# A change to a kernel

A Trainium2 kernel in raw Bass. Each change is traced through the code before it is run; then its result is given, and at the end why.

## The inputs

From the reference program:

~~~python
kernel_name = 'mk_conv_attn_hybrid_d2_conv_nchw128_r4_a0959e'
~~~

The reference program's inputs, by name, type and shape:

~~~text
x: float32 [32, 32, 16, 25]
L0_conv_A_learned: float32 [25, 25]
L0_conv_A_flat: float32 [25, 25]
L0_conv_A_intra: float32 [25, 25]
L0_conv_A_inter: float32 [25, 25]
L0_conv_Wgc: float32 [32, 32]
L0_conv_bn_gc: float32 [4, 32]
L0_conv_Wb1: float32 [8, 32]
L0_conv_bn_b1: float32 [4, 8]
L0_conv_Wt1: float32 [8, 8, 5]
L0_conv_bn_t1: float32 [4, 8]
L0_conv_Wb2: float32 [8, 32]
L0_conv_bn_b2: float32 [4, 8]
L0_conv_Wt2: float32 [8, 8, 5]
L0_conv_bn_t2: float32 [4, 8]
L0_conv_Wb3: float32 [8, 32]
L0_conv_bn_b3: float32 [4, 8]
L0_conv_bn_p3: float32 [4, 8]
L0_conv_Wb4: float32 [8, 32]
L0_conv_bn_b4: float32 [4, 8]
L1_attn_rotation_params: float32 [1024]
L1_attn_entangle_params: float32 [1024]
L1_attn_Wq: float32 [32, 32]
L1_attn_Wk: float32 [32, 32]
L1_attn_Wv: float32 [32, 32]
L1_ffn_W: float32 [32, 32]
L1_ffn_V: float32 [32, 32]
L1_ffn_gamma: float32 [32]
L1_ffn_beta: float32 [32]
~~~

## The kernel

This version passes the check below. Parts that the changes do not touch are left out, as marked.

~~~python
from contextlib import ExitStack
import numpy as np
import concourse.bass as bass
from concourse import mybir
F32 = mybir.dt.float32
BF16 = mybir.dt.bfloat16
I32 = mybir.dt.int32
ALU = mybir.AluOpType
ACT = mybir.ActivationFunctionType
B, C, T, V = 32, 32, 16, 25
N = T * V
NB = 4
G = B // NB
PAIRS = G // 2
P = NB * C
BR, CB, K = 4, C // 4, 5
CH = C // 2
TT, MT = 4, 100
OUTER = (-2, -1, 1, 2)
PAD = 4 * V
# ... lines 21 to 32 stand in the diff
UNITS = (TILES + 1) // 2
ADDS = NB * (FULL - 1)
PROB = TILES * N
RB = 8
TWO_ONES = float(np.frombuffer(np.uint32(0x3F803F80).tobytes(), np.float32)[0])
ARENA = 12600
MEET = (2.0 ** -18) ** 2
COLUMNS = {}
def _place(at, *entries):
    for name, width in entries:
        COLUMNS[name] = (at, width)
        at += width
    return at
LATE_W = _place(0, ("center", P), ("mean", P), ("wT", P), ("w", P), ("vT", P), ("avg4", P), ("tail_ones", P),
                ("mix", P), ("branch", P), ("taps", 2 * P), ("middle", P), ("rotT", P), ("wqT", P), ("entT", P),
                ("wkT", P), ("wvT", P), ("sel", C))
ALL_W = _place(LATE_W, ("al", MT), ("alT", MT), ("intraT", MT), ("interT", MT), ("flatT", MT), ("ident", P),
               ("bn_g", 3), ("bn_b", 3), ("bn_m", 3), ("bn_v", 3), ("keep", 3), ("pass", 3), ("not_first", 1),
               ("third", 1), ("gamma", 1), ("beta", 1), ("eps", 1), ("ones", C))
def build(nc, x_tok, x, consts, out):
    with ExitStack() as ctx:
        def sb(name, shape, dt=F32):
            return ctx.enter_context(nc.sbuf_tensor(name, shape, dt))
        def sem(name):
            return ctx.enter_context(nc.semaphore(name))
        cst = sb("cst", [P, ALL_W])
        def c_(name, rows=P):
            o, w = COLUMNS[name]
            return cst[0:rows, o:o + w]
# ... lines 62 to 68 stand in the diff
        arena = sb("arena", [P, ARENA])
        vb = sb("vb", [P, 2, 4 * P])
        prep = sb("prep", [P, 2 * P + 5 * MT])
        small = sb("small", [P, 64])
        stat = sb("stat", [P, G, 6])
        wc = sb("wc", [P, P])
        flag = sb("flag", [1, 1], I32)
        ps = ctx.enter_context(nc.psum_tensor("ps", [P, 8, 512], F32))
        sq = [sb(f"sq{h}", [P, N])[:, :] for h in range(2)]
        aq = prep[:, 0:2 * P].rearrange("p (k n) -> p k n", k=2)
        mlo = prep[0:MT, 2 * P:2 * P + 2 * MT].rearrange("p (k n) -> p k n", k=2)
        t2, ia, dd = (prep[0:MT, 2 * P + n * MT:2 * P + n * MT + MT] for n in (2, 3, 4))
        cut = [0]
        def piece(width, dt=F32):
            a = arena[:, cut[0]:cut[0] + width]
            cut[0] += width
            return a if dt == F32 else a.bitcast(dt)
        xks = piece(2 * TT * P).rearrange("p (g n) -> p g n", g=2)
        xk = [xks[:, h, :] for h in range(2)]
        y0 = [piece(N) for _ in range(2)]
        y4 = [piece(N) for _ in range(2)]
        zp = [piece(N + 2 * PAD) for _ in range(2)]
        tap_in = [[piece(N) for _ in range(2)] for _ in range(2)]
        mx, ts = y0, y4
        at_1 = max(cut[0], PROB)
        cut[0] = at_1
        rstd = [piece(N) for _ in range(2)]
        xl = [piece(N) for _ in range(2)]
        rk = [piece(N) for _ in range(2)]
        rq = [piece(N) for _ in range(2)]
        kp, qp = ([piece(3 * N // 2, BF16).rearrange("p (s n) -> p s n", n=N) for _ in range(2)]
                  for _ in range(2))
        es = piece(N)
        ep = piece(3 * N // 2, BF16).rearrange("p (s n) -> p s n", n=N)
        sqk, sqq = sq, rstd
        assert max(cut[0], at_1 + PROB + N) <= ARENA
        prob = [arena[:, o:o + PROB].rearrange("p (k n) -> p k n", k=TILES) for o in (0, at_1)]
        rden = arena[:, at_1 + PROB:at_1 + PROB + N]
        psum = sb("psum", [P, 2, NB, N])
        nrm, sq2 = sq
        rs2 = prep[:, 0:N]
        dk, dq = (nc.dram_tensor(name, [G, P, 3 * N], BF16, kind="Internal").ap() for name in ("dk", "dq"))
        de = nc.dram_tensor("de", [PAIRS, P, N], BF16, kind="Internal").ap()
        def col(n, w=1, rows=P):
            return small[0:rows, n:n + w]
# ... lines 114 to 121 stand in the diff
        early_in, late_in, x_tok_in, x_in, one_rows, e_stored, out_done = (
            sem(n) for n in ("early_in", "late_in", "x_tok_in", "x_in", "one_rows",
                             "e_stored", "out_done"))
        kq_stored = [sem("kq_stored0"), sem("kq_stored1")]
        operands_in = [sem("operands_in0"), sem("operands_in1")]
        zeroed, abs_done, dve_c, act_c, pe_c, mlo_ready, prep_done, bn_ready = (
            sem(n) for n in ("zeroed", "abs_done", "dve_c", "act_c", "pe_c", "mlo_ready", "prep_done", "bn_ready"))
        (v_mixed, y0_ready, mixed, y_ready, branched, zp_ready, mx_ready, u_ready, u_act, pooled, tapped, ts_ready,
         t0_ready) = (
            sem(n) for n in ("v_mixed", "y0_ready", "mixed", "y_ready", "branched", "zp_ready", "mx_ready",
                             "u_ready", "u_act", "pooled", "tapped", "ts_ready", "t0_ready"))
        (centered, sq_ready, var_done, ln_ready, rstd_ready, xl_ready, kq_done, k1_ready, q1_ready, rk_ready,
         rq_ready, seconds, parts_ready, v_done, v_ready, e_done, es_ready, e_step, e_ready) = (
            sem(n) for n in ("centered", "sq_ready", "var_done", "ln_ready", "rstd_ready", "xl_ready", "kq_done",
                             "k1_ready", "q1_ready", "rk_ready", "rq_ready", "seconds", "parts_ready", "v_done",
                             "v_ready", "e_done", "es_ready", "e_step", "e_ready"))
        (s_done, e1_done, p_ready, part_sum, psum_used, sums_done, vb_ready, pv_done, rden_ready, nrm_ready,
         t1_ready) = (
            sem(n) for n in ("s_done", "e1_done", "p_ready", "part_sum", "psum_used", "sums_done", "vb_ready",
                             "pv_done", "rden_ready", "nrm_ready", "t1_ready"))
        wc_done, wc_ready, centered2, sq2_ready, var2_done, ln2_ready, rs2_ready, wx_done, u2_ready, stat_ready = (
            sem(n) for n in ("wc_done", "wc_ready", "centered2", "sq2_ready", "var2_done", "ln2_ready", "rs2_ready",
                             "wx_done", "u2_ready", "stat_ready"))
# ... lines 145 to 177 stand in the diff
            return 2 * u, min(2 * u + 2, TILES)
        def slot(par, u):
            return (par * UNITS + u) % 2
        ACT_TAPS = (2, 3)
        def tap_input(par, j, k):
            o = PAD + V * OUTER[k] * (j + 1)
            return tap_in[par][j][C * k:C * k + C, :], zp[par][C * j:C * j + C, o:o + N]
        def at(t, g):
            return t[:, bass.ds(g, 1), :].rearrange("p o n -> p (o n)")
        block = ctx.enter_context(nc.Block())
        @block.sync
        def _(sp):
            sp.dma_start(cst[:, LATE_W:], consts[:, LATE_W:]).then_inc(early_in, 16)
            def load_tokens(i):
                sp.dma_start(xks[0:MT], x_tok[2 * i:2 * i + 2].rearrange("g p n -> p g n")).then_inc(x_tok_in, 16)
            def store(i):
                for par in range(2):
                    g = 2 * i + par
                    sp.wait_ge(parts_ready, 2 * g + 2)
                    kpp, qpp = kp[par], qp[par]
                    for scratch, parts in ((dk, kpp), (dq, qpp)):
                        sp.dma_start(scratch[bass.ds(g, 1)].rearrange("o p (s n) -> (o p) s n", n=N),
                                     parts).then_inc(kq_stored[par], 16)
            def store_e(i):
                sp.wait_ge(e_ready, i + 1 + CREDIT1)
                sp.dma_start(de[bass.ds(i, 1)].rearrange("o p n -> p (o n)"), ep[:, 2, :]).then_inc(e_stored, 16)
            def load_operands(i, par):
                g = 2 * i + par
                sp.wait_ge(kq_stored[par], 32 * i + 32 + CREDIT_DMA)
                sp.wait_ge(e_stored, 16 * i + 16 + CREDIT_DMA)
                for dst, scratch, parts in ((ka, dk, (0, 0, 1, 1)), (qa, dq, (1, 2, 1, 2)),
                                            (kb, dk, (0, 2)), (qb, dq, (0, 1))):
                    for s, part in enumerate(parts):
                        sp.dma_start(dst[par][C * s:C * s + C, :, :],
# ... lines 212 to 214 left out
                for h, (dst, row) in enumerate(((kb, 2 * C), (qb, 2 * C + 3))):
                    sp.dma_start(dst[par][row:row + 3, :, :], rows[par, h, 0:3]).then_inc(operands_in[par], 16)
            load_tokens(0)
            sp.dma_start(cst[:, 0:LATE_W], consts[:, 0:LATE_W]).then_inc(late_in, 16)
            sp.dma_start(t0[:, :, :], x.rearrange("g p n -> p g n")).then_inc(x_in, 16)
            for s in (*kq_stored, e_stored):
                sp.sem_inc(s, CREDIT_DMA)
            sp.wait_ge(zeroed, 8)
            for h in range(2):
                sp.dma_start(kb[h][67:70, :, :], qb[h][64:67, :, :]).then_inc(one_rows, 16)
            sp.wait_ge(one_rows, 32)
            for i in range(PAIRS - 1):
                sp.wait_ge(v_mixed, 2 * i + 2)
                load_tokens(i + 1)
            def load_next(i, par):
                sp.wait_ge(s_done, UNITS * (2 * i + par - 1))
                load_operands(i, par)
            for i in range(PAIRS - 1):
                store(i)
                store_e(i)
                if i < 2:
                    load_operands(0, i)
            store(PAIRS - 1)
            load_next(1, 0)
            store_e(PAIRS - 1)
            load_next(1, 1)
            for i in range(2, PAIRS):
# ... lines 242 to 253 stand in the diff
                store_output(2)
        @block.gpsimd
        def _(pool):
            fills = [(zp[h][:, o:o + PAD], 0.0) for h in range(2) for o in (0, PAD + N)]
            fills += [(t[h][64:96, :, :].rearrange("p b n -> p (b n)").bitcast(F32), v)
                      for t, v in ((kb, 0.0), (qb, TWO_ONES)) for h in range(2)]
            for n, (t, v) in enumerate(fills):
                if n:
                    pool.wait_ge(zeroed, n)
                nc.gpsimd.memset(t, v).then_inc(zeroed, 1)
            pool.wait_ge(zeroed, len(fills))
            pool.wait_ge(early_in, 16)
            def square_parts(i):
                a, b, f = (ep[:, s, :] for s in range(3))
                pool.wait_ge(es_ready, 2 * i + 2 + CREDIT)
                pool.wait_ge(e_stored, 16 * i + CREDIT_DMA)
                nc.gpsimd.tensor_tensor(a, es, c_("not_first").to_broadcast([P, N]), ALU.mult).then_inc(e_step, 1)
                pool.wait_ge(e_step, 3 * i + 1)
                nc.gpsimd.tensor_tensor(es, es, a, ALU.add).then_inc(e_step, 1)
                pool.wait_ge(e_step, 3 * i + 2)
                nc.gpsimd.tensor_tensor(b, es, c_("third").to_broadcast([P, N]), ALU.mult).then_inc(e_step, 1)
                pool.wait_ge(e_step, 3 * i + 3)
                nc.gpsimd.tensor_tensor(f, es, b, ALU.add).then_inc(e_ready, 1)
            def values(g, par):
                nc.gpsimd.tensor_copy(vb[:, par, 0:P * FULL],
                                      vst[:, bass.ds(g, 1), 0:P * FULL].rearrange("p o n -> p (o n)"))
                nc.gpsimd.tensor_tensor(
                    vb[:, par, P * FULL:].rearrange("p (b c) -> p b c", b=NB),
                    vst[:, bass.ds(g, 1), P * FULL:].to_broadcast([P, NB, C]),
                    c_("tail_ones").rearrange("p (b c) -> p b c", b=NB), ALU.mult).then_inc(vb_ready, 1)
# ... lines 284 to 294 left out
        def _(act):
# ... lines 296 to 299 left out
            nc.scalar.activation(bn_ln, c_("bn_v"), ACT.Ln, bias=c_("eps")).then_inc(act_c, 1)
            act.wait_ge(act_c, 1)
            nc.scalar.activation(bn_r, bn_ln, ACT.Exp, scale=-0.5).then_inc(act_c, 1)
# ... lines 303 to 305 left out
            nc.scalar.activation(dcol, dln, ACT.Exp, scale=-0.5).then_inc(act_c, 1)
            act.wait_ge(bn_ready, 1)
            def y_relu(i):
                for par in range(2):
                    act.wait_ge(mixed, 2 * i + par + 1)
                    nc.scalar.activation(y4[par], ps[:, 2 * par + 1, 0:N], ACT.Relu, bias=bn_h2[:, S_GC:S_GC + 1],
                                         scale=bn_s2[:, S_GC:S_GC + 1]).then_inc(y_ready, 1)
            def z_part(par, lo, hi, f):
                return nc.scalar.activation(zp[par][lo:hi, PAD:PAD + N], ps[lo:hi, 2 * par, 0:N], f,
                                            bias=bn_h2[lo:hi, S_Z:S_Z + 1], scale=bn_s2[lo:hi, S_Z:S_Z + 1])
# ... lines 316 to 325 left out
            def t_relu(i):
                for par in range(2):
                    g = 2 * i + par
                    act.wait_ge(ts_ready, g + 1)
                    nc.scalar.activation(at(t0, g), ts[par], ACT.Relu,
                                         bias=bn_h2[:, S_POST:S_POST + 1]).then_inc(t0_ready, 1)
# ... lines 332 to 335 left out
            def inverse_roots(i):
                for par in range(2):
                    act.wait_ge(var_done, 2 * i + par + 1)
                    nc.scalar.activation(rstd[par], ps[:, 5 + 2 * par, 0:N], ACT.Ln,
                                         bias=c_("eps")).then_inc(ln_ready, 1)
                for par in range(2):
                    act.wait_ge(ln_ready, 2 * i + par + 1)
                    nc.scalar.activation(rstd[par], rstd[par], ACT.Exp, scale=-0.5).then_inc(rstd_ready, 1)
# ... lines 344 to 356 left out
            def e_copies(i):
                for par in range(2):
                    act.wait_ge(e_done, 2 * i + par + 1)
                    act.wait_ge(e_ready, i + 1)
                    lo, hi = 2 * C * par, 2 * C * (par + 1)
                    nc.scalar.copy(es[lo:hi], ps[lo:hi, 5 + 2 * par, 0:N]).then_inc(es_ready, 1)
            def v_and_squares(i):
                for par in range(2):
# ... lines 365 to 369 left out
                    lo, hi = 2 * C * par, 2 * C * (par + 1)
                    nc.scalar.copy(es[lo:hi], ps[lo:hi, 5 + 2 * par, 0:N]).then_inc(es_ready, 1)
# ... lines 372 to 383 left out
            def inner(g, par, u):
                act.wait_ge(s_done, UNITS * g + u + 1)
                lo, hi = tiles(u)
                o = 2 * slot(par, u)
                nc.scalar.activation(prob[par][:, lo:hi, :], ps[:, o:o + hi - lo, 0:N], ACT.Exp,
                                     scale=2.0).then_inc(e1_done, 1)
            def outer(g, par, u):
                act.wait_ge(e1_done, UNITS * g + u + 1)
                lo, hi = tiles(u)
                p = prob[par][:, lo:hi, :]
                nc.scalar.activation(p, p, ACT.Exp).then_inc(p_ready, 1)
            def norm2(g, step, banks=NORM_BANKS):
# ... lines 396 to 398 left out
                elif step == 1:
# ... lines 400 to 402 left out
                    nc.scalar.activation(rs2, ps[:, banks[0], 0:N], ACT.Ln, bias=c_("eps")).then_inc(ln2_ready, 1)
                else:
                    act.wait_ge(ln2_ready, g + 1)
                    nc.scalar.activation(rs2, rs2, ACT.Exp, scale=-0.5).then_inc(rs2_ready, 1)
            def last_reciprocals():
# ... lines 408 to 411 left out
                nc.scalar.activation(rden, rden, ACT.Exp, scale=-1.0).then_inc(rden_ready, 1)
# ... lines 413 to 430 left out
                        norm2(g - 2, 0)
            for step, first, end in ((squares, 0, 2), (inverse_roots, 2, 3), (kq_firsts, 3, 5),
                                     (v_and_squares, 5, UNITS)):
                step(PAIRS - 1)
                for u in range(first, end):
                    inner(0, 0, u)
                    if u:
                        outer(0, 0, u - 1)
            for g in range(1, G):
                weights(g, g % 2)
            outer(G - 1, 1, UNITS - 1)
            for step in range(1, 3):
                norm2(G - 3, step)
            norm2(G - 2, 0, LAST_BANKS[G - 2])
            last_reciprocals()
            for step in range(1, 3):
                norm2(G - 2, step, LAST_BANKS[G - 2])
            for step in range(3):
                norm2(G - 1, step, LAST_BANKS[G - 1])
            act.wait_ge(bn_c, 3)
            nc.scalar.activation(lnv, nvar, ACT.Ln, bias=c_("eps"), scale=-1.0).then_inc(bn_act, 1)
            act.wait_ge(bn_act, 1)
# ... lines 453 to 470 stand in the diff
            steps(L - SKIP)
            act.wait_ge(flag_ok, 1)
            with act.If(act.value_load(flag[0:1, 0:1], min_val=0, max_val=1) != 0):
                with act.Fori(0, NC - 1) as k:
                    steps(2 * L - SKIP + L * k)
        @block.vector
        def _(dve):
            count = [0]
            def link(ins, s=dve_c, c=count):
                c[0] += 1
                ins.then_inc(s, 1)
                dve.wait_ge(s, c[0])
            dve.wait_ge(early_in, 16)
            dve.wait_ge(abs_done, 1)
            link(nc.vector.tensor_scalar(dmax, rowsum, 1e-6, None, ALU.max))
            dve.wait_ge(act_c, 4)
            link(nc.vector.tensor_scalar(dd, c_("ident", MT)[:, 0:MT], dcol, None, ALU.mult))
            link(nc.vector.tensor_tensor(bn_s, bn_r, c_("bn_g"), ALU.mult))
            link(nc.vector.tensor_tensor(bn_ms, bn_s, c_("bn_m"), ALU.mult))
            link(nc.vector.tensor_tensor(bn_h, c_("bn_b"), bn_ms, ALU.subtract))
            dve.wait_ge(pe_c, 1)
            link(nc.vector.scalar_tensor_tensor(out=ia, in0=ps[0:MT, 2, 0:MT], scalar=dcol,
                                                in1=c_("ident", MT)[:, 0:MT], op0=ALU.mult, op1=ALU.add))
            link(nc.vector.tensor_tensor(bn_h2, bn_h, c_("keep"), ALU.mult))
            link(nc.vector.tensor_tensor(bn_s, bn_s, c_("keep"), ALU.mult))
            link(nc.vector.tensor_tensor(bn_s2, bn_s, c_("pass"), ALU.add))
# ... lines 497 to 522 left out
            def add_x(i):
                for par in range(2):
                    dve.wait_ge(tapped, 2 * i + par + 1)
                    nc.vector.scalar_tensor_tensor(out=ts[par], in0=ps[:, 2 * par + 1, 0:N],
                                                   scalar=bn_s2[:, S_POST:S_POST + 1], in1=at(t0, 2 * i + par),
                                                   op0=ALU.mult, op1=ALU.add).then_inc(ts_ready, 1)
            def norm(i):
                for par in range(2):
                    g = 2 * i + par
                    dve.wait_ge(rstd_ready, g + 1)
                    nc.vector.tensor_tensor(xl[par], ps[:, 4 + 2 * par, 0:N], rstd[par],
                                            ALU.mult).then_inc(xl_ready, 1)
# ... lines 535 to 543 left out
            def parts(i, pars=(0, 1)):
                for par in pars:
                    g = 2 * i + par
                    for n, (r, p, slots) in enumerate(((rk, kp, K_AT), (rq, qp, Q_AT))):
                        dve.wait_ge((rk_ready, rq_ready)[n], g + 1)
                        nc.vector.tensor_copy(p[par][:, slots[1], :], r[par]).then_inc(seconds, 1)
                    for n, (r, p, slots) in enumerate(((rk, kp, K_AT), (rq, qp, Q_AT))):
# ... lines 551 to 575 left out
            def add_tiles(g, par, u):
                dve.wait_ge(p_ready, UNITS * g + u + 1)
                for t in range(*tiles(u)):
# ... lines 579 to 582 left out
                    if k == 1:
                        a = prob[par][:, t - 1, :]
                    else:
                        a = dst
                        dve.wait_ge(part_sum, ADDS * g + (FULL - 1) * b + k - 1)
                    nc.vector.tensor_tensor(dst, a, prob[par][:, t, :], ALU.add).then_inc(part_sum, 1)
            def reciprocals(g, first=False):
                dve.wait_ge(sums_done, g + 1)
                if first:
                    for h in range(2):
                        dve.wait_ge(kq_stored[h], 32 * PAIRS + CREDIT_DMA)
                else:
                    dve.wait_ge(nrm_ready, g)
                nc.vector.reciprocal(rden, ps[:, 5, 0:N]).then_inc(rden_ready, 1)
            def quotient(g, first=False):
                dve.wait_ge(pv_done, g + 1)
                dve.wait_ge(rden_ready, g + 1)
                if not first:
                    dve.wait_ge(t1_ready, g)
                nc.vector.tensor_tensor(nrm, ps[:, 4, 0:N], rden, ALU.mult).then_inc(nrm_ready, 1)
            def residual(g):
                dve.wait_ge(nrm_ready, g + 1)
                nc.vector.tensor_tensor(at(t0, g), at(t0, g), nrm, ALU.add).then_inc(t1_ready, 1)
# ... lines 606 to 617 stand in the diff
                    dve.wait_ge(psum_used, g - 1)
                for u in range(UNITS - 1):
                    add_tiles(g, par, u)
                    if since > 2 and u == 0:
                        project2(g - 3)
                    if since > 0 and u == 2:
                        reciprocals(g - 1, first=since == 1)
                    if since > 2 and u == 2 and g < G - 1:
                        stats(g - 3)
                    if since > 0 and u == (4 if g < G - 1 else 2):
                        quotient(g - 1, first=since == 1)
                        residual(g - 1)
            for g in range(G):
                attend(g, g % 2)
            project2(G - 3)
            stats(G - 4)
            stats(G - 3)
            quotient(G - 1)
            residual(G - 1)
            project2(G - 2, LAST_BANKS[G - 2])
            stats(G - 2)
            project2(G - 1, LAST_BANKS[G - 1])
            stats(G - 1)
            bc = [0]
            def blink(ins):
                link(ins, bn_c, bc)
            dve.wait_ge(stat_ready, G)
            blink(nc.vector.bn_aggr(mv, stat[:, :, :].rearrange("p g s -> p (g s)")))
            blink(nc.vector.scalar_tensor_tensor(out=mv[:, 1:2], in0=mv[:, 0:1], scalar=mv[:, 0:1], in1=mv[:, 1:2],
                                                 op0=ALU.mult, op1=ALU.add))
            nc.vector.memset(yb[:, 0, :, :], 0.0)
            dve.wait_ge(bn_pe, 1)
            nc.vector.tensor_scalar(tot, ps[:, SMALL_BANK, 0:2], -1.0, None, ALU.mult).then_inc(bn_pe, 1)
            dve.wait_ge(bn_pe, 2)
            blink(nc.vector.scalar_tensor_tensor(out=nvar, in0=tot[:, 0:1], scalar=tot[:, 0:1], in1=tot[:, 1:2],
                                                 op0=ALU.mult, op1=ALU.add))
            dve.wait_ge(bn_act, 2)
# ... lines 655 to 702 stand in the diff
            dve.wait_ge(cmp_c, 2)
            nc.vector.tensor_tensor(ys, yd, yd, ALU.mult).then_inc(cmp_c, 1)
            dve.wait_ge(cmp_c, 3)
            nc.vector.tensor_scalar(yd, ys, MEET, None, ALU.is_le, ALU.add, accum_out=okc).then_inc(cmp_c, 1)
            dve.wait_ge(cmp_pe, 1)
            nc.vector.tensor_scalar(flag[0:1, 0:1], ps[0:1, SMALL_BANK, 0:1], float(P * COLS), None,
                                    ALU.not_equal).then_inc(flag_ok, 1)
# ... lines 710 to 723 stand in the diff
            mm_ = nc.tensor.matmul
            for s in (v_ready, es_ready):
                pe.sem_inc(s, CREDIT)
            pe.sem_inc(e_ready, CREDIT1)
            def warm():
                mm_(ps[0:PAD, 4, 0:PAD], zp[0][:, 0:PAD], zp[0][:, 0:PAD], start=True, stop=True)
            pe.wait_ge(zeroed, 1)
            for _ in range(WARM_FIRST):
                warm()
            pe.wait_ge(dve_c, 2)
            mm_(ps[0:MT, 2, 0:MT], t2, dd, start=True, stop=True).then_inc(pe_c, 1)
            for _ in range(WARM):
                warm()
            pe.wait_ge(dve_c, 6)
            mm_(ps[0:MT, 2, 0:MT], c_("intraT", MT), ia, start=True, stop=True).then_inc(pe_c, 1)
            mm_(ps[0:MT, 3, 0:MT], c_("interT", MT), ia, start=True, stop=True).then_inc(pe_c, 1)
            for _ in range(WARM):
                warm()
            pe.wait_ge(dve_c, 10)
            mm_(ps[0:MT, 0, 0:MT], c_("flatT", MT), t2, start=True, stop=True).then_inc(pe_c, 1)
            for _ in range(WARM):
                warm()
            pe.wait_ge(mlo_ready, 1)
            def mix_v(i):
                pe.wait_ge(x_tok_in, 16 * i + 16)
                for par in range(2):
# ... lines 750 to 753 left out
                    for tt in range(TT):
                        for h in range(2):
                            o = P * tt + NB * CH * h
                            last = mm_(ps[NB * CH * h:NB * CH * (h + 1), 2 * par, MT * tt:MT * tt + MT],
# ... lines 758 to 760 left out
            def mix_c(i):
                for par in range(2):
# ... lines 763 to 765 left out
                    mm_(ps[:, 2 * par + 1, 0:N], c_("mix"), y0[par], start=True, stop=True).then_inc(mixed, 1)
            def branches(i):
                for par in range(2):
                    pe.wait_ge(y_ready, 2 * i + par + 1)
                    mm_(ps[:, 2 * par, 0:N], c_("branch"), y4[par], start=True, stop=True).then_inc(branched, 1)
            def taps(i, pars=(0, 1)):
                for par in pars:
                    o = COLUMNS["taps"][0]
                    for j in range(2):
# ... lines 775 to 777 left out
                        mm_(ps[:, 2 * par + 1, 0:N], cst[:, o + P * j:o + P * j + P], tap_in[par][j],
# ... lines 779 to 781 left out
                    mm_(ps[:, 2 * par + 1, 0:N], c_("middle"), zp[par][:, PAD:PAD + N],
                        start=False, stop=True).then_inc(tapped, 1)
            def center(i):
                for par in range(2):
# ... lines 786 to 789 left out
                    mm_(ps[:, 4 + 2 * par, 0:N], c_("center"), at(t0, g), start=True, stop=True).then_inc(centered, 1)
            def variance(i):
                for par in range(2):
# ... lines 793 to 795 left out
                    mm_(ps[:, 5 + 2 * par, 0:N], c_("mean"), sq[par], start=True, stop=True).then_inc(var_done, 1)
            def project_kq(i):
                for par in range(2):
                    pe.wait_ge(xl_ready, 2 * i + par + 1)
                    mm_(ps[:, 4 + 2 * par, 0:N], aq[:, 1, :], xl[par], start=True, stop=True)
                    mm_(ps[:, 5 + 2 * par, 0:N], aq[:, 0, :], xl[par], start=True, stop=True).then_inc(kq_done, 1)
            def value_products(g, bank):
                for k in range(FULL):
                    mm_(ps[:, bank, P * k:P * k + P], xl[g % 2][:, P * k:P * k + P], c_("wvT"),
                        start=True, stop=True, skip_group_check=True)
                for b in range(NB):
                    last = mm_(ps[C * b:C * b + C, bank, P * FULL:P * FULL + C], xl[g % 2][:, N - C:N],
# ... lines 808 to 812 left out
            def entropies(i):
                pe.wait_ge(rq_ready, 2 * i + 2)
                for par in range(2):
                    for n, s in enumerate((sqk, sqq)):
                        o = 2 * C * par + C * n
                        last = mm_(ps[o:o + C, 5 + 2 * par, 0:N], c_("sel"), s[par], start=True, stop=True,
                                   skip_group_check=True)
                    last.then_inc(e_done, 1)
            def project_v(i):
                for par in range(2):
# ... lines 823 to 826 left out
                    for n, s in enumerate((sqk, sqq)):
                        o = 2 * C * par + C * n
                        last = mm_(ps[o:o + C, 5 + 2 * par, 0:N], c_("sel"), s[par], start=True, stop=True,
# ... lines 830 to 834 left out
            mm_(ps[:, 6, 0:P], c_("rotT"), c_("wqT"), start=True, stop=True).then_inc(pe_c, 1)
            mm_(ps[:, 7, 0:P], c_("entT"), c_("wkT"), start=True, stop=True).then_inc(pe_c, 1)
            mm_(ps[:, 5, 0:P], c_("center"), c_("wT"), start=True, stop=True).then_inc(wc_done, 1)
# ... lines 838 to 851 left out
            def scores(g, par, u):
                if u >= 2 or not isinstance(g, int) or g > 0:
                    pe.wait_ge(e1_done, UNITS * g + u - 1)
                for t in range(*tiles(u)):
# ... lines 856 to 860 left out
                    for row, b, o, keys in blocks:
                        for kk, qq, rows, first in ((ka, qa, P, True), (kb, qb, 96, False)):
                            last = mm_(ps[row:row + keys, bank, 0:N],
# ... lines 864 to 866 left out
            def sums(g, par, first):
# ... lines 868 to 870 left out
                for b in range(NB):
                    last = mm_(ps[C * b:C * b + C, 5, 0:N], c_("ones"), psum[:, par, b, :], start=True, stop=False,
                               skip_group_check=True)
                last.then_inc(psum_used, 1)
            def tail_sums(g, par):
                pe.wait_ge(p_ready, UNITS * (g + 1))
                mm_(ps[:, 5, 0:N], c_("tail_ones"), prob[par][:, TILES - 1, :], start=False, stop=True,
                    skip_group_check=True).then_inc(sums_done, 1)
            def products(g, par, k, first):
# ... lines 880 to 884 left out
                if k == FULL:
                    mm_(ps[:, 4, 0:N], vb[:, par, P * k:P * k + P], prob[par][:, TILES - 1, :], start=False, stop=True,
                        skip_group_check=True).then_inc(pv_done, 1)
                    return
                for b in range(NB):
                    mm_(ps[C * b:C * b + C, 4, 0:N], vb[:, par, P * k + C * b:P * k + C * b + C],
                        prob[par][:, FULL * b + k, :], start=(k == 0), stop=False, skip_group_check=True)
            def center2(g, banks=NORM_BANKS):
# ... lines 893 to 897 left out
                mm_(ps[:, banks[0], 0:N], c_("center"), t0[:, g, :], start=True, stop=True).then_inc(centered2, 1)
            def project2(g, banks=NORM_BANKS):
# ... lines 900 to 902 left out
                mm_(ps[:, banks[1], 0:N], wc[:, :], t0[:, g, :], start=True, stop=True).then_inc(wx_done, 1)
            def variance2(g, banks=NORM_BANKS):
                pe.wait_ge(sq2_ready, g + 1)
                mm_(ps[:, banks[0], 0:N], c_("mean"), sq2, start=True, stop=True).then_inc(var2_done, 1)
            PRODUCTS_AT = (1, 2, 4, 5)
            def attend(g, par):
                since = g if isinstance(g, int) else G
                for u in range(UNITS):
                    scores(g, par, u)
                    if since > 0 and u in PRODUCTS_AT:
                        products(g - 1, 1 - par, PRODUCTS_AT.index(u), first=since == 1)
                    if since > 0 and u == 3:
                        sums(g - 1, 1 - par, first=since == 1)
# ... lines 916 to 925 left out
                for u in range(first, end):
                    scores(0, 0, u)
            pe.wait_ge(v_ready, G + CREDIT)
            pe.wait_ge(es_ready, G + CREDIT)
            for g in range(1, G):
                pe.wait_ge(operands_in[g % 2], LOADED * (g // 2 + 1))
                attend(g, g % 2)
            for k in range(2):
                products(G - 1, 1, k, False)
            center2(G - 2, LAST_BANKS[G - 2])
            sums(G - 1, 1, False)
            tail_sums(G - 1, 1)
            for k in range(2, FULL + 1):
                products(G - 1, 1, k, False)
            variance2(G - 2, LAST_BANKS[G - 2])
            project2(G - 2, LAST_BANKS[G - 2])
            center2(G - 1, LAST_BANKS[G - 1])
            variance2(G - 1, LAST_BANKS[G - 1])
            project2(G - 1, LAST_BANKS[G - 1])
            def prime(bank):
                mm_(ps[:, bank, 0:PRIMED], ka[0][:, 0, 0:P], ka[0][:, 0:2, :].rearrange("p b n -> p (b n)")[:, 0:PRIMED],
                    start=True, stop=True).then_inc(primed, 1)
# ... lines 948 to 973 stand in the diff
            steps(1)
            pe.wait_ge(cmp_c, 4)
            mm_(ps[0:1, SMALL_BANK, 0:1], okc, c_("ones")[:, 0:1], start=True, stop=True).then_inc(cmp_pe, 1)
            pe.wait_ge(flag_ok, 1)
            with pe.If(pe.value_load(flag[0:1, 0:1], min_val=0, max_val=1) != 0):
                with pe.Fori(0, NC - 1) as k:
                    steps(k + 2)
def _blocks(a, n):
    r, c = a.shape
    m = np.zeros((n * r, n * c), a.dtype)
    for k in range(n):
        m[k * r:k * r + r, k * c:k * c + c] = a
    return m
def _constants(i):
    f = np.float32
    m = np.zeros((P, ALL_W), f)
    def put(name, a):
        o, w = COLUMNS[name]
        a = np.asarray(a)
        assert a.shape[1] == w, name
        m[0:a.shape[0], o:o + w] = a
    put("ident", np.eye(P, dtype=f))
# ... lines 996 to 998 left out
    bn = np.ones((4, P, 3), f)
    bn[:, :, 0] = np.tile(i["L0_conv_bn_gc"], (1, NB))
    for j, name in enumerate(("bn_b1", "bn_b2", "bn_b3", "bn_b4")):
        bn[:, C * j:C * j + C, 1] = np.tile(i["L0_conv_" + name], (1, NB))
    for b in range(NB):
        for j, name in enumerate(("bn_t1", "bn_t2", "bn_p3")):
            bn[:, C * b + CB * j:C * b + CB * j + CB, 2] = i["L0_conv_" + name]
    for k, name in enumerate(("bn_g", "bn_b", "bn_m", "bn_v")):
        put(name, bn[k])
    keep = np.ones((P, 3), f)
# ... lines 1009 to 1017 left out
    put("ones", np.ones((P, C), f))
    in_tail = (np.arange(P)[:, None] % C >= C - TAIL).astype(f)
    put("tail_ones", in_tail * _blocks(np.ones((C, C), f), NB))
# ... lines 1021 to 1024 left out
    for b in range(NB):
# ... lines 1026 to 1028 left out
        for j, name in enumerate(("Wt1", "Wt2")):
            w = i["L0_conv_" + name]
            for k, d in enumerate(OUTER):
# ... lines 1032 to 1050 left out
    put("vT", _blocks(i["L1_ffn_V"].T, NB))
# ... lines 1052 to 1067 left out
~~~

## The check

Each version is built for the chip and then run in the instruction-level simulator with its race detector on. The run must end, and the outputs must be finite and agree with the reference within bounds. A version can fail by a data race, a semaphore race, a deadlock, NaN or inf, wrong values, a read of memory that it has not written, or a refusal by the build. The simulator fills memory that was never written with NaN and refuses most reads of bytes that still belong to an earlier tile.

## Change 1, to the kernel above

~~~diff
--- before.py
+++ after.py
@@ -21,12 +21,14 @@
 EPS = 1e-5
 L = 10
 NC = N // L
-PLACES = 9
-SKIP = 1
+PLACES = 8
+ROOM = 4
+SKIP = 2
 FILL = 256
-FILLS_FIRST = 10
+FILLS_FIRST = 3
 COLS = G * NC
-HALF = COLS // 2
+CHAINS = ((0, 3), (3, 6), (6, 8))
+WIDE = 3 * NC
 FULL = N // P
 TAIL = N - FULL * P
 TILES = NB * FULL + 1
@@ -62,7 +64,7 @@
         t0 = sb("t0", [P, G, N])
         vst = sb("vst", [P, G, P * FULL + C])
         ka, kb, qa, qb = ([sb(f"{name}{h}", [P, NB, N], BF16) for h in range(2)] for name in ("ka", "kb", "qa", "qb"))
-        ul = sb("ul", [P, 2, L, G // 2, NC])
+        ul = sb("ul", [P, L, G, NC])
         yb = sb("yb", [P, L + 1, G, NC])
         ys, yd = (sb(name, [P, G, NC])[:, :, :] for name in ("ys", "yd"))
         outs = sb("outs", [P, G, N])
@@ -114,8 +116,8 @@
         rowsum, dmax, dln, dcol = (col(n, 1, MT) for n in range(4))
         bn_ln, bn_r, bn_s, bn_ms, bn_h = (col(4 + 3 * n, 3) for n in range(5))
         bn_s2, bn_h2 = col(19, 3), col(22, 3)
-        mv, tot, nvar, lnv, rsv, scl, shf, okc = (
-            col(25, 2), col(27, 2), *(col(n) for n in range(29, 35)))
+        mv, tot, nvar, lnv, rsv, scl, shf, okc, shf_first = (
+            col(25, 2), col(27, 2), *(col(n) for n in range(29, 36)))
         S_GC, S_Z, S_POST = 0, 1, 2
         K_AT, Q_AT = (0, 1, 2), (1, 2, 0)
         plain_ready = sem("plain_ready")
@@ -145,33 +147,32 @@
         log_ready = sem("log_ready")
         bn_c, bn_pe, bn_act, primed, cmp_c, cmp_pe, flag_ok, added = (
             sem(n) for n in ("bn_c", "bn_pe", "bn_act", "primed", "cmp_c", "cmp_pe", "flag_ok", "added"))
-        start_ok = [sem("start_ok0"), sem("start_ok1")]
-        seeded = [sem("seeded0"), sem("seeded1")]
-        pre = [sem("pre0"), sem("pre1")]
-        y_ok = [sem("y_ok0"), sem("y_ok1")]
+        start_ok = [sem(f"start_ok{h}") for h in range(len(CHAINS))]
+        seeded = [sem(f"seeded{h}") for h in range(len(CHAINS))]
+        pre = [sem(f"pre{h}") for h in range(len(CHAINS))]
+        y_ok = [sem(f"y_ok{h}") for h in range(len(CHAINS))]
         CREDIT = 2
         CREDIT1 = 1
         CREDIT_DMA = 16
-        OUT_G = 2
         LOADED = 14 * 16
         WARM_FIRST, WARM = 10, 2
-        SLOT = HALF
-        PRIMED = 3 * SLOT
-        PRIME_ORDER = (0, 4, 1, 5, 2, 6)
-        FILL_BANK, SMALL_BANK = 3, 7
-        LAST_STEP_ADDS = L + 1
+        PRIMED = ROOM * WIDE
+        PRIME_ORDER = (0, 2, 4, 1, 3, 5)
+        FILL_BANK, SMALL_BANK = 6, 7
+        LAST_STEP_ADDS = L - 1 + len(CHAINS)
         def by_step(t, s):
             return t[:, :, :].rearrange("p g (c s) -> p s (g c)", s=L)[:, bass.ds(s, 1), :].rearrange("p o n -> p (o n)")
         NORM_BANKS = (6, 7)
         LAST_BANKS = {G - 2: (0, 1), G - 1: (2, 3)}
         def place(sweep, s):
             return s - SKIP - 1 if sweep == 0 else s % PLACES
-        def step_slot(h, p):
-            return ps[:, 4 * h + p // 3, SLOT * (p % 3):SLOT * (p % 3 + 1)]
+        def step_slot(h, p, steps=1):
+            width = (CHAINS[h][1] - CHAINS[h][0]) * NC
+            return ps[:, 2 * h + p // ROOM, width * (p % ROOM):width * (p % ROOM + steps)]
         def seed_count(sweep, s):
-            return s // 3 + 1 + (PLACES // 3 + 1) * sweep - 1 if sweep else (s - SKIP - 1) // 3 + 1
-        def y_half(h, s):
-            return yb[:, s, 4 * h:4 * h + 4, :].rearrange("p g c -> p (g c)")
+            return s // ROOM + (PLACES // ROOM + 1) * sweep if sweep else (s - SKIP - 1) // ROOM + 1
+        def y_part(h, s):
+            return yb[:, s, CHAINS[h][0]:CHAINS[h][1], :].rearrange("p g c -> p (g c)")
         def apart(eng):
             eng.wait_ge(early_in, 16)
         def tiles(u):
@@ -242,12 +243,10 @@
                 for par in range(2):
                     load_next(i, par)
             def store_output(sums):
-                for h in range(2):
+                for h, (lo, hi) in enumerate(CHAINS):
                     sp.wait_ge(added, LAST_STEP_ADDS * (sums - 1) + L + h)
-                    for g in range(4 * h, 4 * h + 4, OUT_G):
-                        sp.dma_start(out[g:g + OUT_G].rearrange("g p n -> p g n"),
-                                     outs[:, g:g + OUT_G, :]).then_inc(out_done, 16)
-                sp.wait_ge(out_done, 16 * (G // OUT_G) * sums)
+                    sp.dma_start(out[lo:hi].rearrange("g p n -> p g n"), outs[:, lo:hi, :]).then_inc(out_done, 16)
+                sp.wait_ge(out_done, 16 * len(CHAINS) * sums)
             store_output(1)
             sp.wait_ge(flag_ok, 1)
             with sp.If(sp.value_load(flag[0:1, 0:1], min_val=0, max_val=1) != 0):
@@ -453,18 +452,18 @@
             nc.scalar.activation(rsv, lnv, ACT.Exp, scale=-0.5).then_inc(bn_act, 1)
             nc.scalar.preload_act_table_set("sigmoid_and_others")
             def step(h, sweep, s):
-                nc.scalar.activation(y_half(h, s + 1), step_slot(h, place(sweep, s)), ACT.Sigmoid).then_inc(y_ok[h], 1)
+                nc.scalar.activation(y_part(h, s + 1), step_slot(h, place(sweep, s)), ACT.Sigmoid).then_inc(y_ok[h], 1)
             def steps(base):
                 for s in range(L):
-                    for h in range(2):
+                    for h in range(len(CHAINS)):
                         act.wait_ge(pre[h], base + s)
                         step(h, 1, s)
-            for h in range(2):
-                act.wait_ge(bn_c, 5)
-                nc.scalar.activation(y_half(h, SKIP + 1), ul[:, h, SKIP, :, :].rearrange("p g c -> p (g c)"),
-                                     ACT.Sigmoid, bias=shf, scale=scl).then_inc(y_ok[h], 1)
+            act.wait_ge(bn_c, 6)
+            for h, (lo, hi) in enumerate(CHAINS):
+                nc.scalar.activation(y_part(h, SKIP + 1), ul[:, SKIP, lo:hi, :].rearrange("p g c -> p (g c)"),
+                                     ACT.Sigmoid, bias=shf_first, scale=scl).then_inc(y_ok[h], 1)
             for s in range(SKIP + 1, L):
-                for h in range(2):
+                for h in range(len(CHAINS)):
                     act.wait_ge(pre[h], s - SKIP)
                     step(h, 0, s)
             act.wait_ge(cmp_c, 1)
@@ -606,12 +605,12 @@
             def project2(g, banks=NORM_BANKS):
                 dve.wait_ge(wx_done, g + 1)
                 dve.wait_ge(rs2_ready, g + 1)
-                nc.vector.tensor_tensor(ul[:, g // 4, :, g % 4, :],
+                nc.vector.tensor_tensor(ul[:, :, g, :],
                                         ps[:, banks[1], 0:N].rearrange("p (c s) -> p s c", s=L),
                                         rs2.rearrange("p (c s) -> p s c", s=L), ALU.mult).then_inc(u2_ready, 1)
             def stats(g):
                 dve.wait_ge(u2_ready, g + 1)
-                nc.vector.bn_stats(stat[:, g, :], ul[:, g // 4, :, g % 4, :]).then_inc(stat_ready, 1)
+                nc.vector.bn_stats(stat[:, g, :], ul[:, :, g, :]).then_inc(stat_ready, 1)
             def attend(g, par):
                 since = g if isinstance(g, int) else G
                 if since > 1:
@@ -655,48 +654,47 @@
             blink(nc.vector.tensor_tensor(scl, rsv, c_("gamma"), ALU.mult))
             blink(nc.vector.scalar_tensor_tensor(out=shf, in0=tot[:, 0:1], scalar=scl, in1=c_("beta"),
                                                  op0=ALU.mult, op1=ALU.add))
+            blink(nc.vector.scalar_tensor_tensor(out=shf_first, in0=ps[:, SMALL_BANK, 8:9], scalar=0.5, in1=shf,
+                                                 op0=ALU.mult, op1=ALU.add))
             def seed(h, sweep, lo, hi):
-                o = SLOT * (place(sweep, lo) % 3)
-                nc.vector.tensor_scalar(ps[:, 4 * h + place(sweep, lo) // 3, o:o + SLOT * (hi - lo)],
-                                        ul[:, h, lo:hi, :, :].rearrange("p s g c -> p (s g c)"),
+                nc.vector.tensor_scalar(step_slot(h, place(sweep, lo), hi - lo).rearrange("p (s n) -> p s n", s=hi - lo),
+                                        ul[:, lo:hi, CHAINS[h][0]:CHAINS[h][1], :].rearrange("p s g c -> p s (g c)"),
                                         scl, shf, ALU.mult, ALU.add).then_inc(seeded[h], 1)
             def chain(h, base):
+                lo, hi = CHAINS[h]
                 dve.wait_ge(y_ok[h], base)
-                nc.vector.tensor_copy(yb[:, 0, 4 * h:4 * h + 4, 1:NC],
-                                      yb[:, L, 4 * h:4 * h + 4, 0:NC - 1]).then_inc(start_ok[h], 1)
-            FIRST = ((SKIP + 1, SKIP + 4), (SKIP + 4, SKIP + 7), (SKIP + 7, L))
-            LATER = ((0, 3), (3, 6), (6, 9))
+                nc.vector.tensor_copy(yb[:, 0, lo:hi, 1:NC], yb[:, L, lo:hi, 0:NC - 1]).then_inc(start_ok[h], 1)
+            FIRST = ((SKIP + 1, SKIP + 1 + ROOM), (SKIP + 1 + ROOM, L))
+            LATER = ((0, ROOM), (ROOM, 2 * ROOM))
             for lo, hi in FIRST:
-                for h in range(2):
-                    dve.wait_ge(primed, 1 + PRIME_ORDER.index(4 * h + place(0, lo) // 3))
+                for h in range(len(CHAINS)):
+                    dve.wait_ge(primed, 1 + PRIME_ORDER.index(2 * h + place(0, lo) // ROOM))
                     seed(h, 0, lo, hi)
-            for lo, hi in LATER[:-1]:
-                for h in range(2):
-                    dve.wait_ge(y_ok[h], hi + 1)
-                    seed(h, 1, lo, hi)
-            for h in range(2):
+            for h in range(len(CHAINS)):
+                dve.wait_ge(y_ok[h], ROOM + 1)
+                seed(h, 1, *LATER[0])
+            for h in range(len(CHAINS)):
                 chain(h, L - SKIP)
             nc.vector.tensor_copy(ys, yb[:, L, :, :]).then_inc(cmp_c, 1)
-            for h in range(2):
-                seed(h, 1, *LATER[-1])
+            for h in range(len(CHAINS)):
+                seed(h, 1, *LATER[1])
             def last_seeds(base):
-                for h in range(2):
-                    dve.wait_ge(y_ok[h], base + 3)
+                for h in range(len(CHAINS)):
+                    dve.wait_ge(y_ok[h], base + ROOM)
                     seed(h, 1, PLACES, L)
             def add_residual(base, seeding=False):
                 for j in range(L - 1):
-                    if seeding and j == 3:
+                    if seeding and j == ROOM:
                         last_seeds(base)
-                    for h in range(2):
+                    for h in range(len(CHAINS)):
                         dve.wait_ge(y_ok[h], base + j + 1)
                     nc.vector.tensor_tensor(by_step(outs, j), by_step(t0, j),
                                             yb[:, j + 1, :, :].rearrange("p g c -> p (g c)"),
                                             ALU.add).then_inc(added, 1)
-                for h in range(2):
+                for h, (lo, hi) in enumerate(CHAINS):
                     dve.wait_ge(y_ok[h], base + L)
-                    nc.vector.tensor_tensor(by_step(outs[:, 4 * h:4 * h + 4, :], L - 1),
-                                            by_step(t0[:, 4 * h:4 * h + 4, :], L - 1),
-                                            y_half(h, L), ALU.add).then_inc(added, 1)
+                    nc.vector.tensor_tensor(by_step(outs[:, lo:hi, :], L - 1), by_step(t0[:, lo:hi, :], L - 1),
+                                            y_part(h, L), ALU.add).then_inc(added, 1)
             add_residual(L - SKIP, seeding=True)
             dve.wait_ge(cmp_c, 1)
             nc.vector.tensor_tensor(yd, yb[:, L, :, :], ys, ALU.subtract).then_inc(cmp_c, 1)
@@ -710,14 +708,14 @@
             dve.wait_ge(flag_ok, 1)
             with dve.If(dve.value_load(flag[0:1, 0:1], min_val=0, max_val=1) != 0):
                 with dve.Fori(0, NC - 1) as k:
-                    for h in range(2):
+                    for h in range(len(CHAINS)):
                         chain(h, 2 * L - SKIP + L * k)
                         for lo, hi in LATER:
                             seed(h, 1, lo, hi)
                     last_seeds(2 * L - SKIP + L * k)
-                for h in range(2):
+                for h in range(len(CHAINS)):
                     dve.wait_ge(y_ok[h], 2 * L - SKIP + L * (NC - 1))
-                dve.wait_ge(out_done, 16 * (G // OUT_G))
+                dve.wait_ge(out_done, 16 * len(CHAINS))
                 add_residual(2 * L - SKIP + L * (NC - 2))
         @block.tensor
         def _(pe):
@@ -948,26 +946,26 @@
             def fill():
                 mm_(ps[:, FILL_BANK, 0:FILL], ka[0][:, 0, 0:P], ka[0][:, 0, 0:FILL], start=True, stop=True)
             pe.wait_ge(bn_c, 2)
+            mm_(ps[:, SMALL_BANK, 8:9], c_("vT"), c_("ones")[:, 0:1], start=True, stop=True)
             mm_(ps[:, SMALL_BANK, 0:2], c_("avg4"), mv, start=True, stop=True).then_inc(bn_pe, 1)
             for bank in PRIME_ORDER:
                 prime(bank)
             for _ in range(FILLS_FIRST):
                 fill()
             def step(h, sweep, s):
-                mm_(step_slot(h, place(sweep, s)), c_("vT"), y_half(h, s), start=False, stop=True,
+                mm_(step_slot(h, place(sweep, s)), c_("vT"), y_part(h, s), start=False, stop=True,
                     skip_group_check=True).then_inc(pre[h], 1)
-                fill()
             def steps(sweep):
                 for s in range(L):
-                    for h in range(2):
-                        pe.wait_ge(seeded[h], seed_count(1, s) + (PLACES // 3 + 1) * (sweep - 1))
+                    for h in range(len(CHAINS)):
+                        pe.wait_ge(seeded[h], seed_count(1, s) + (PLACES // ROOM + 1) * (sweep - 1))
                         if s == 0:
                             pe.wait_ge(start_ok[h], sweep)
                         else:
                             pe.wait_ge(y_ok[h], L * sweep - SKIP + s)
                         step(h, 1, s)
             for s in range(SKIP + 1, L):
-                for h in range(2):
+                for h in range(len(CHAINS)):
                     pe.wait_ge(seeded[h], seed_count(0, s))
                     pe.wait_ge(y_ok[h], s - SKIP)
                     step(h, 0, s)
~~~

### Trace

1. Hunks in order.
 - Constants: `PLACES` 9→8, `ROOM = 4`, `SKIP` 1→2, `FILLS_FIRST` 3, `CHAINS` (0,3),(3,6),(6,8), `WIDE = 3*NC` = 120.
 - `ul` becomes [P, L, G, NC].
 - `small` gains column 35, `shf_first`.
 - `start_ok`, `seeded`, `pre`, `y_ok` get three members each. `step_slot` uses banks 2h and 2h+1. `FILL_BANK` is 6, `LAST_STEP_ADDS` 12.
 - SP: three output DMAs per sum.
 - ACT: three chains, first activation with `shf_first`, wait `bn_c` 6.
 - DVE: `project2` and `stats` indices, `shf_first`, seeds, chains, residual adds, fallback loop.
 - PE: one extra matmul into bank 7 column 8, `fill()` dropped from `step`, three chains.

2. Shapes. NC = 40, so chain widths are 120, 120, 80. A bank holds 4 slots: 480 fp32 = 1920 bytes, inside 2048. `PRIMED` = 4·120 = 480, which covers the 320 columns of chain 2. The names `range(29, 36)` give seven columns for nvar, lnv, rsv, scl, shf, okc, shf_first; column 35 lies inside 64 and `bn_h2` ends at 24. `ul` keeps its size. Semaphores grow by four; the named ones total about 94, under the 256 of the chip.

3. Does `ul` keep legal views? `project2` writes `ul[:, :, g, :]`, [P,10,40], matching "p s c" of both inputs. In `seed`, `ul[:, lo:hi, CHAINS, :]` merges (g c): g steps 40 and c counts 40, so it is contiguous. The destination is `step_slot(h, place, hi-lo)` split as (s n), with n = width. For (0,4): slots 0..3 of bank 2h. For (4,8): place 4, slots 0..3 of bank 2h+1. For FIRST (3,7): place 0, four slots; (7,10): place 4, three slots. For (8,10): place 0, two slots. All stay in one bank.

4. Seed counts. Sweep 0: s=3..6 needs (s-3)//4+1 = 1, s=7..9 needs 2; FIRST delivers 1, then 2. Sweep 1: s//4+3 gives 3 for s=0..3, 4 for s=4..7, 5 for s=8,9; LATER[0], LATER[1] and `last_seeds` deliver 3, 4, 5. Each further sweep adds 3, the number of seeds the fallback body issues. These agree.

5. `y_ok` and `pre`. The first activation writes yb[3] and gives `y_ok` 1. PE at s=3 waits s-SKIP = 1 and reads yb[3]. After s=9, `y_ok` = 8 and `pre` = 7. Sweep 1, s=0: ACT waits `pre` 8, the eighth increment. PE s=1 waits 10·1-2+1 = 9, reached after s=0. After sweep 1, `y_ok` = 18 and `pre` = 17; the fallback waits `pre` 18 first. The final wait is 18+390 = 408, equal to 8+10+390. `add_residual` base 398 ends at 408.

6. Can a seed overwrite a live slot or collide with PE or ACT in a bank? LATER[0] writes bank 2h after `y_ok` 5, meaning s=3..6 have been read; PE and ACT are then on places 4..6, bank 2h+1. PE cannot return to bank 2h before `seeded` 3. LATER[1] writes bank 2h+1 after `chain` has waited 8, so s=9 is read; sweep 1's early steps are in bank 2h. `last_seeds(8)` waits 12, so s=0..3 are read; s=4..7 live in bank 2h+1, and s=8 waits `seeded` 5. In the fallback `chain` waits 18+10k before both LATER seeds, and `last_seeds` waits four more. Every handover is by bank, so the bank × quadrant collision rule of the Trainium skill's PSUM page is met.

7. Priming and bits. PRIME_ORDER (0,2,4,1,3,5): FIRST[0] for h=0,1,2 waits `primed` 1, 2, 3; FIRST[1] waits 4, 5, 6. Each wait names the right bank. `prime` uses start=True over 480 columns and sets the bits; that PSUM page states VectorE writes leave bits alone, so `start=False` matmuls add onto the seeds. Fills go to bank 6, disjoint from banks 0..5 and 7.

8. Who last used banks 0..7 before priming? PE waits `bn_c` 2, after `bn_aggr`, after `stat_ready` G, after all `u2_ready`. That covers `project2` reads of banks 1, 3, 7 and, through `rs2_ready`, ACT's reads of banks 0, 2, 6. Banks 4 and 5 were read for `quotient(G-1)`, earlier on DVE and, through `rden_ready`, by ACT. Closed.

9. The new matmul: `mm_(ps[:, SMALL_BANK, 8:9], c_("vT"), c_("ones")[:, 0:1], start=True, stop=True)`, followed by one into 0:2 with start=True that carries `bn_pe`. Does the second destroy column 8? The PSUM page says `first_mm` clears bits, not data. Nothing accumulates on column 8 afterwards. Is it finished when DVE reads it? Matmuls complete in program order by the TensorE page, and DVE passed `bn_pe` 1 before `tot`. The first group is closed by stop=True before the second opens. The next write to bank 7 is the `okc` matmul behind `cmp_c` 4, after the `shf_first` blink.

10. `bn_c` values: bn_aggr 1, mv 2, nvar 3, scl 4, shf 5, shf_first 6. `act.wait_ge(bn_c, 6)` covers scl and shf_first. `link` makes DVE wait after shf, so `in1=shf` is fresh. Formula: 0.5·(V·1)+shf is the bias of the preactivation with a previous state of 0.5.

11. Does starting at s=2 spoil values? Sweep 0 is only a guess; sweep 1 recomputes from yb[L] of the previous chunk, and column 0 of yb[0] is the memset zero. `MEET` compares the two yb[L]; if they differ too much the fallback runs 39 more sweeps, which is exact for 40 chunks. A poorer guess costs time rather than values.

12. yb hazards. `ys` copies yb[L] after all three chains reached 8; ACT waits `cmp_c` 1 before rewriting. The copy into yb[0] precedes `start_ok`, awaited by PE at s=0. Fallback rewriting of yb[L] follows `start_ok` and hence the copy. `add_residual` reads finish before `flag_ok` on the in-order DVE; the adds wait `base+j+1` on all three chains, including before `last_seeds`.

13. Deadlock? DVE waits 5 need seeds 1 only; waits 8 need seeds 2, already issued; waits 12 need seeds 3, `start_ok` and `cmp_c`, all issued before. PE s=8 needs seeds 5, issued once s=3 is done. Removing `fill()` takes no increment away.

14. Output. `added` reaches 9, then 10, 11, 12; SP waits L+h = 10, 11, 12 and again 22, 23, 24. Three DMAs give `out_done` 48, awaited in full by SP and by DVE before rewriting `outs`. `by_step` on three groups merges (g c), since 40·10 = 400, giving 120 columns against `y_part`.

15. Weighing. No count, bank or view disagrees. The riskiest new access is DVE's read of `ps[:, SMALL_BANK, 8:9]` after a second start=True in that bank; `dve.wait_ge(bn_pe, 1)` and the bits-not-data rule close it. A residual doubt is the simulator's group check on that pair, which has no skip flag but is closed by stop=True. The version is forecast to pass.

Verdict before the run: it passes the check (chance of passing: 86 in 100).

### Result

The version passed the check. It also gave the right result on a Trainium2 chip.

## Why change 1 passed

A near version failed with a data race:

~~~text
PsumBankConflict: PSUM bank conflict (core 0): DVE READ(ps) and the earlier PE WRITE(ps) both use PSUM bank 7, partitions 0-31, and nothing orders them: the earlier instruction is PE instruction #657 and engine DVE is only synchronized with PE instructions through #656.
Prior Instruction I-2792 :  PE Matmult out=[dt.float32@ps_set+3592:[[4096, 128], [1, 1]]] in=[dt.float32@cst_set+2859:[[2891, 128], [1, 1]], dt.float32@cst_set+512:[[2891, 128], [1, 128]]] start_tensor_calc=True stop_tensor_calc=True tile_size=(128, 128) tile_position=(0, 0)  update:S[half_done]++1
[cut]
~~~

From that version to this one:

~~~diff
--- before.py
+++ after.py
@@ -146,6 +146,6 @@
                              "wx_done", "u2_ready", "stat_ready"))
         log_ready = sem("log_ready")
-        bn_c, bn_pe, bn_act, half_done, primed, cmp_c, cmp_pe, flag_ok, added = (
-            sem(n) for n in ("bn_c", "bn_pe", "bn_act", "half_done", "primed", "cmp_c", "cmp_pe", "flag_ok", "added"))
+        bn_c, bn_pe, bn_act, primed, cmp_c, cmp_pe, flag_ok, added = (
+            sem(n) for n in ("bn_c", "bn_pe", "bn_act", "primed", "cmp_c", "cmp_pe", "flag_ok", "added"))
         start_ok = [sem(f"start_ok{h}") for h in range(len(CHAINS))]
         seeded = [sem(f"seeded{h}") for h in range(len(CHAINS))]
@@ -655,5 +655,4 @@
             blink(nc.vector.scalar_tensor_tensor(out=shf, in0=tot[:, 0:1], scalar=scl, in1=c_("beta"),
                                                  op0=ALU.mult, op1=ALU.add))
-            dve.wait_ge(half_done, 1)
             blink(nc.vector.scalar_tensor_tensor(out=shf_first, in0=ps[:, SMALL_BANK, 8:9], scalar=0.5, in1=shf,
                                                  op0=ALU.mult, op1=ALU.add))
@@ -948,6 +947,6 @@
                 mm_(ps[:, FILL_BANK, 0:FILL], ka[0][:, 0, 0:P], ka[0][:, 0, 0:FILL], start=True, stop=True)
             pe.wait_ge(bn_c, 2)
+            mm_(ps[:, SMALL_BANK, 8:9], c_("vT"), c_("ones")[:, 0:1], start=True, stop=True)
             mm_(ps[:, SMALL_BANK, 0:2], c_("avg4"), mv, start=True, stop=True).then_inc(bn_pe, 1)
-            mm_(ps[:, SMALL_BANK, 8:9], c_("vT"), c_("ones")[:, 0:1], start=True, stop=True).then_inc(half_done, 1)
             for bank in PRIME_ORDER:
                 prime(bank)
~~~

The easiest place to break is bank 7, where PE now writes `ps[:, SMALL_BANK, 8:9]` beside the averages in `0:2`. DVE reads the results of these two matmuls in two places: into `tot`, after `dve.wait_ge(bn_pe, 1)`, and later into `shf_first`.

PE issues the column 8 matmul first and puts `.then_inc(bn_pe, 1)` on the `avg4` matmul behind it. The Trainium skill's TensorE page says matmuls complete in program order, so one wait covers both writes. No later PE write enters bank 7 until the `okc` matmul, which waits for `cmp_c` 4.

The near version issued the column 8 matmul after the one carrying `bn_pe`. In the message, offset 3592 is 7·512+8 and the update is `half_done`, so PE #657 is that matmul, and DVE was synchronized only through #656. The message does not name the DVE read, but the code leaves only the `tot` read. #656 is the `avg4` matmul issued just before, so DVE had passed `bn_pe` 1, and the `shf_first` read stood behind `dve.wait_ge(half_done, 1)`.

The deciding rule is from the skill's PSUM page and the message: two engines on one bank × quadrant must be ordered, even at disjoint columns. The second start=True does no harm to column 8, because by the PSUM page `first_mm` clears bits, not data.

The trace in hindsight. The forecast was right. Step 9 decided it: it takes `bn_pe` 1 together with program-order completion, and it finds that the next bank 7 write is the `okc` matmul behind `cmp_c` 4. That closes both DVE reads, though the step never names the `tot` read against the column 8 write, which is the pair that failed in the near version. Recounts agree: 94 semaphores, `bn_c` 6, offset 3592, final `y_ok` 408, `out_done` 48. Step 8 rests partly on left-out lines in `norm2` and `last_reciprocals`. The pass settles step 15's doubt about the simulator's group check on the two bank 7 matmuls. Whether the fallback sweeps ran is not shown.

To carry over. When a second matmul is added to a PSUM bank × quadrant that another engine reads, check that it is issued no later than the matmul whose semaphore the first reader of that bank waits for, or that it is otherwise ordered with that reader, as the `okc` matmul is by `cmp_c` 4, even if the columns are disjoint.
